# A change to a kernel

A Trainium2 kernel in Tile. Each change is traced through the code before it is run; then its result is given, and at the end why.

## The inputs

From the reference program:

~~~python
kernel_name = 'mk_conv_seq_d2_conv_nhwc512_17ea09'
~~~

The reference program's inputs, by name, type and shape:

~~~text
x: float32 [8, 32, 32, 512]
L0_conv_gn_scale: float32 [512]
L0_conv_gn_bias: float32 [512]
L0_conv_w_qkv: float32 [512, 1536]
L0_conv_b_qkv: float32 [1536]
L0_conv_w_out: float32 [512, 512]
L0_conv_b_out: float32 [512]
L1_conv_ln_g: float32 [512]
L1_conv_ln_b: float32 [512]
L1_conv_wq: float32 [512, 512]
L1_conv_bq: float32 [512]
L1_conv_wv: float32 [512, 512]
L1_conv_bv: float32 [512]
L1_conv_dw_w: float32 [512, 1, 7, 7]
L1_conv_dw_b: float32 [512]
L1_conv_pw_w: float32 [2, 512, 1, 1]
L1_conv_mq_w: float32 [512, 512]
L1_conv_mq_b: float32 [512]
L1_conv_mk_w: float32 [512, 512]
L1_conv_mk_b: float32 [512]
L1_conv_mv_w: float32 [512, 512]
L1_conv_mv_b: float32 [512]
L1_conv_mo_w: float32 [512, 512]
L1_conv_mo_b: float32 [512]
L1_conv_mlp_w: float32 [512, 512]
L1_conv_mlp_b: float32 [512]
~~~

## The kernel

This version passes the check below. Parts that the changes do not touch are left out, as marked.

~~~python
from contextlib import ExitStack
import concourse.bass as bass
import concourse.tile as tile
from concourse import mybir
from concourse.bass import ds, ts
from concourse.masks import make_identity
from concourse._compat import with_exitstack
F32 = mybir.dt.float32
I32 = mybir.dt.int32
AF = mybir.ActivationFunctionType
ALU = mybir.AluOpType
AX = mybir.AxisListType
PSUM = bass.MemoryType.PSUM
DRAM = bass.MemoryType.DRAM
P = 128
B = 8
H = W = 32
S = H * W
C = 512
NC = C // P
NT = S // P
QB = 512
NQB = S // QB
NQT = QB // P
NH = 8
HD = 64
NHP = NH // 2
GRP = 16
G = 16
NS = G * G
KS = 7
SQ = 32
NSQ = P // SQ
PADS = 2
PADW = W + 6
PADH = H + 5
class InOrder:
    class Engine:
        def __init__(self, tc, engine):
            self.tc, self.engine = tc, engine
        def __getattr__(self, name):
            op = getattr(self.engine, name)
            def issue(*args, **kwargs):
                return self.tc.keep_in_program_order(op(*args, **kwargs))
            return issue
    def __init__(self, tc):
        self.nc = tc.nc
        for name in ("tensor", "vector", "scalar", "gpsimd", "sync"):
            setattr(self, name, InOrder.Engine(tc, getattr(tc.nc, name)))
    def __getattr__(self, name):
        return getattr(self.nc, name)
class Attention:
# ... lines 53 to 72 stand in the diff
        if u["at"] == 0:
            self.sums = self.work.tile([P, NQT, 2], F32, tag="sums", name="sums", bufs=3)
        u["sums"] = self.sums
        sc = [self.ps_sc.tile([P, 2 * QB], F32, tag="sc", name="sc") for _ in range(2)]
        for i in range(n):
            for k0 in range(0, nk, QB):
                w = min(QB, nk)
                for h in range(2):
                    rows = ds(h * HD, HD)
                    nc.tensor.matmul(
                        sc[h][:, ds(i * nk + k0, w)],
                        lhsT=u["q"][rows, ts(i, P)],
                        rhs=u["k"][rows, ds(k0, w)],
# ... lines 86 to 88 left out
        nmax = [self.work.tile([P, NQT], F32, tag="nmax", name="nmax", bufs=6) for _ in range(2)]
        for h in range(2):
            nc.vector.tensor_reduce(
                nmax[h][:, 0:n], sc[h].rearrange("p (i k) -> p i k", i=n), AX.X, ALU.max, negate=True
            )
        es = []
        for h in range(2):
            e = self.work.tile([P, 2 * QB], F32, tag="e", name="e", bufs=2)
            for i in range(n):
                nc.scalar.activation(
                    e[:, ts(i, nk)], sc[h][:, ts(i, nk)], AF.Exp, bias=nmax[h][:, i : i + 1],
                    accum_out=u["sums"][:, u["at"] + i, h : h + 1],
# ... lines 101 to 125 stand in the diff
        if u["at"] == 0:
            self.av = self.ps_av.tile([P, QB], F32, tag="av", name="av")
        for j in range(nkt):
            for h in range(2):
# ... lines 130 to 143 stand in the diff
        nc.vector.reciprocal(rs, sums)
        self.rep = self.work.tile([P, QB], F32, tag="rep", name="rep", bufs=1)
        nc.vector.tensor_copy(
            self.rep.rearrange("p (n d) -> p n d", d=HD),
            rs.rearrange("p i h -> p (i h)").unsqueeze(2).to_broadcast([P, 2 * NQT, HD]),
        )
    def turn(self):
        nc = self.nc
        ps = self.ps_mm.tile([P, QB], F32, tag="mm", name="mm")
        for i in range(NQT):
            nc.tensor.transpose(ps[:, ts(i, P)], self.rep[:, ts(i, P)], self.ident)
        self.inv = self.work.tile([P, QB], F32, tag="inv", name="inv", bufs=1)
        nc.scalar.copy(self.inv, ps)
    def scale(self, out):
        self.nc.vector.tensor_tensor(out, self.av, self.inv, ALU.mult)
class MovedAttention(Attention):
    @staticmethod
    def by_blocks(keys):
        return keys.rearrange("p (j q s) -> p s j q", s=NSQ, q=SQ)
    def push(self, between=None, **u):
        es = self.scores(u)
        if between is not None:
            between()
        n = u["at"] % 2
        if n == 0:
            self.sq = self.work.tile([P, 2, NSQ, NT, 2, SQ], F32, tag="sq", name="sq")
        for h in range(2):
            self.nc.vector.transpose(
                self.sq[:, h, :, :, n, :],
                es[h].rearrange("p (s j q) -> p s j q", s=NSQ, q=SQ),
            )
        return self.moved() if n == 1 else None
    def moved(self):
        et = self.work.tile([P, 2, NSQ, NT, 2, SQ], F32, tag="et", name="et")
        for s in range(NSQ):
            for r in range(NSQ):
                self.nc.sync.dma_start(
                    et[ds(s, SQ, NSQ), :, r].rearrange("p h j n q -> p h (j n q)"),
                    self.sq[ts(r, SQ), :, s].rearrange("p h j n q -> p h (j n q)"),
                )
        return et
    def part(self, et, v, half):
        if half == 0:
            self.av = self.ps_av.tile([P, QB], F32, tag="av", name="av")
        av = self.av[:, ts(half, 2 * P)].rearrange("p (n r q) -> p r n q", n=2, q=SQ)
# ... lines 189 to 198 left out
def attention_then_deformable_attention(
# ... lines 200 to 214 left out
    dw_w: bass.AP,
    dw_b: bass.AP,
    pw_w: bass.AP,
    mq_w: bass.AP,
    mq_b: bass.AP,
    mk_w: bass.AP,
    mk_b: bass.AP,
    mv_w: bass.AP,
    mv_b: bass.AP,
    mo_w: bass.AP,
    mo_b: bass.AP,
    mlp_w: bass.AP,
    mlp_b: bass.AP,
    out: bass.AP,
):
# ... lines 230 to 232 left out
    const = ctx.enter_context(tc.tile_pool(name="const", bufs=1))
    dram = ctx.enter_context(tc.tile_pool(name="dram", bufs=1, space=DRAM))
    ps_mm = ctx.enter_context(tc.tile_pool(name="ps_mm", bufs=3, space=PSUM))
    ps_sc = ctx.enter_context(tc.tile_pool(name="ps_sc", bufs=2, space=PSUM))
    ps_av = ctx.enter_context(tc.tile_pool(name="ps_av", bufs=1, space=PSUM))
    ident = const.tile([P, P], F32, tag="ident", name="ident")
    make_identity(nc, ident)
    minus_half = const.tile([P, NC], F32, tag="minus_half", name="minus_half")
    nc.gpsimd.memset(minus_half, -0.5)
    mid = [dram.tile([S, C], F32, tag=f"mid{b}", name=f"mid{b}") for b in range(B)]
    hat_d = [dram.tile([P, NT, C], F32, tag=f"hat{b}", name=f"hat_d{b}") for b in range(B)]
    def mm_tile():
        return ps_mm.tile([P, QB], F32, tag="mm", name="mm")
    def by_chunk(w):
        return w.rearrange("(c p) o -> p c o", p=P)
    def load_w(pool, w, name):
        t = pool.tile([P, NC, w.shape[1]], F32, tag=name, name=name)
        nc.sync.dma_start(t, by_chunk(w))
        return t
    def load_cols(pool, v, name):
        t = pool.tile([P, v.shape[0] // P], F32, tag=name, name=name)
        with nc.allow_non_contiguous_dma(reason="a vector onto partitions"):
            nc.sync.dma_start(t, v.rearrange("(c p) -> p c", p=P))
        return t
    def load_row(pool, v, name):
# ... lines 258 to 264 stand in the diff
            for c in range(NC):
                nc.tensor.matmul(
                    ps[:, o : o + 1],
                    lhsT=w[:, c, ts(o, P)],
                    rhs=vec[:, c : c + 1],
# ... lines 270 to 276 stand in the diff
        ps = mm_tile()
        for c in range(NC):
            nc.tensor.matmul(
                ps, lhsT=rep[:, c, :], rhs=w[:, c, :], start=(c == 0), stop=(c == NC - 1)
            )
        nc.vector.tensor_tensor(dst, ps, dst, ALU.add)
    def rstd(dst, var, eps):
        nc.vector.tensor_scalar(dst, var, eps, None, ALU.add)
        nc.gpsimd.tensor_tensor(dst, dst, minus_half[:, 0 : dst.shape[1]], ALU.pow)
    def project(lhsT, rhs):
        ps = mm_tile()
        out = ps[:, 0 : rhs(0).shape[-1]]
        for c in range(NC):
            nc.tensor.matmul(out, lhsT=lhsT(c), rhs=rhs(c), start=(c == 0), stop=(c == NC - 1))
        return out
    due = []
    def at(place, step):
        due.append((place, len(due), step))
    def run_due(until):
        now = sorted(x for x in due if x[0] < until)
        due[:] = [x for x in due if x[0] >= until]
        for x in now:
            x[2]()
    o_first = dram.tile([P, NC, NS], F32, tag="o_first", name="o_first")
    def conv_pad(pad, ps, bq_row, half):
        nc.vector.tensor_tensor(
            pad[:, ds(3 + half * (H // 2), H // 2), ds(3, W)],
            ps.rearrange("p (i j) -> p i j", j=W),
            bq_row.rearrange("p (i j) -> p i j", j=W),
            ALU.add,
        )
    def conv_tap(acc, pad, dww, cb, u, v, part=None):
        tap = dww[:, cb, u * KS + v : u * KS + v + 1]
        src = pad[:, ds(u, G, 2), ds(v, G, 2)]
        acc = acc.rearrange("p (i j) -> p i j", j=G)
        first = u == 0 and v == 0
        if part is not None:
            to = acc if first else part().rearrange("p (i j) -> p i j", j=G)
            nc.scalar.activation(to, src, AF.Copy, scale=tap)
            if not first:
                nc.gpsimd.tensor_tensor(acc, to, acc, ALU.add)
        elif first:
            nc.vector.tensor_scalar(acc, src, tap, None, ALU.mult)
        else:
            nc.vector.scalar_tensor_tensor(acc, src, tap, acc, ALU.mult, ALU.add)
    with ExitStack() as l0:
        wp = l0.enter_context(tc.tile_pool(name="w0", bufs=1))
        work = l0.enter_context(tc.tile_pool(name="work0", bufs=2))
        nc = InOrder(tc)
        NX = 4
        xs = {}
        def load_x(b, t):
            if b < B:
                xs[b, t] = work.tile([P, C], F32, tag="x", name="x", bufs=NX)
# ... lines 331 to 353 left out
        nc.gpsimd.affine_select(
            out=g3, in_=g3, pattern=[[-GRP, ng], [0, GRP]], compare_op=ALU.is_ge,
            fill=0.0, base=0, channel_multiplier=1,
        )
        nc.gpsimd.affine_select(
            out=g3, in_=g3, pattern=[[GRP, ng], [0, GRP]], compare_op=ALU.is_ge,
            fill=0.0, base=GRP - 1, channel_multiplier=-1,
        )
        att = MovedAttention(nc, ident, ps_mm, ps_sc, ps_av, work)
        xTs, qkv = {}, {}
        def norm_steps(b, start):
            room = {}
            def turn(t):
# ... lines 367 to 375 left out
                blk, last = divmod(t, NQT)
# ... lines 377 to 379 left out
            def gather():
                mv = room["mv"] = work.tile([P, NC, 2], F32, tag="mv", name="mv")
                stats = room["stats"]
                for c in range(NC):
                    nc.vector.bn_aggr(mv[:, c, :], stats[:, c, :, :].rearrange("p s f -> p (s f)"))
# ... lines 385 to 399 left out
            def norm():
                xT, mu, rs = xTs[b], room["mu"], room["rs"]
                for c in range(NC):
                    nc.vector.tensor_scalar(
                        xT[:, c, :], xT[:, c, :], mu[:, c : c + 1], rs[:, c : c + 1],
                        ALU.subtract, ALU.mult,
                    )
# ... lines 407 to 412 left out
            def rows(name, w0, bias, blk):
                if blk == 0:
                    room[name] = work.tile([P, S], F32, tag=name, name=name)
                xT = xTs[b]
                ps = project(lambda c: wqkv[:, c, ds(w0, P)], lambda c: xT[:, c, ts(blk, QB)])
                out = room[name][:, ts(blk, QB)]
                if name == "k":
                    out = room[name].rearrange("p (s j q) -> p s j q", s=NSQ, q=SQ)
                    out, ps = out[:, :, ts(blk, NQT), :], att.by_blocks(ps)
                nc.scalar.activation(out, ps, AF.Identity, bias=bias)
# ... lines 423 to 445 left out
        def out_steps(b, attT, start, step, places=None):
# ... lines 447 to 450 left out
            def fetch(t):
                room[t] = work.tile([P, C], F32, tag="xr", name="xr", bufs=6)
                nc.gpsimd.dma_start(room[t], src[:, t, :])
            def add(t):
                nc.gpsimd.tensor_tensor(room[t], room[t], bout, ALU.add)
            def out(t):
                xr = room[t]
                ps = project(
                    lambda c: attT[c, t // NQT][:, ts(t % NQT, P)], lambda c: wout[:, c, :]
                )
                nc.vector.tensor_tensor(xr, ps, xr, ALU.add)
                to_mid.dma_start(dst[:, t, :], xr)
                stats = work.tile([P, 6], F32, tag="stats", name="stats1", bufs=2)
                mv = room["mv", t] = work.tile([P, 3], F32, tag="mv1", name="mv1", bufs=3)
                nc.vector.bn_stats(stats, xr)
                nc.vector.bn_aggr(mv[:, 0:2], stats)
                rstd(mv[:, 2:3], mv[:, 1:2], 1e-5)
            def norm(t):
                xr, mv = room[t], room["mv", t]
                hat = work.tile([P, C], F32, tag="hat", name="hat", bufs=3)
                nc.vector.tensor_scalar(
                    hat, xr, mv[:, 0:1], mv[:, 2:3], ALU.subtract, ALU.mult
                )
                nc.gpsimd.tensor_tensor(hat, hat, lng_row, ALU.mult)
                nc.gpsimd.tensor_tensor(hat, hat, lnb_row, ALU.add)
                to_hat.dma_start(hat_d[b][:, t, :], hat)
# ... lines 477 to 488 left out
            def scale():
                t = attT[hp, blk] = work.tile([P, QB], F32, tag="attT", name="attT", bufs=NQB * NHP)
                att.scale(t)
# ... lines 492 to 498 left out
        def first_conv(n):
            room = {"pad": {}, "o": {}}
            def fetch():
# ... lines 502 to 504 left out
                room["bq"] = wp.tile([P, C], F32, tag="bq_x", name="bq_x")
                nc.gpsimd.dma_start(room["bq"], bq.partition_broadcast(P))
                room["dww"] = wp.tile([P, NC, KS * KS], F32, tag="dww_x", name="dww_x")
# ... lines 508 to 510 left out
                part = work.tile([P, C], F32, tag="hat", name="part_x", bufs=3)
                o = work.tile([P, C], F32, tag="hat", name="o_x", bufs=3)
# ... lines 513 to 515 left out
            def fetch2():
                pads = wp.tile([P, NC, 3 * C], F32, tag="wqkv", name="pads_x")
# ... lines 518 to 525 left out
                    work.tile([P, C], F32, tag="xr", name="hat_x", bufs=6) for _ in range(2)
# ... lines 527 to 532 left out
            def fill(cb, par):
                hat = room["hat", cb][par]
                ps = project(lambda c: hat[:, ts(c, P)], lambda c: room["w"][c])
                conv_pad(room["pad"][cb], ps, room["bq"], par)
            def tap(cb, i, part):
                conv_tap(
                    room["o"][cb], room["pad"][cb], room["dww"], cb, i // KS, i % KS,
                    (lambda: room["part"][:, ts(i % 2, NS)]) if part else None,
                )
# ... lines 542 to 545 left out
            taps = KS * KS
# ... lines 547 to 554 left out
            for j in range(2 * taps):
                cb, i = divmod(j, taps)
                if j < 10:
                    place = n + 27.3 + 0.45 * j
                elif j < 26:
                    place = last_places(n + per, (j - 10) // 2)[2] + 0.02
                else:
                    place = n + per + 12
                at(place, lambda cb=cb + 2, i=i: tap(cb, i, False))
            at(n + per + 13, lambda: store(2))
            at(n + per + 13, lambda: store(3))
        per = NHP * NT
        norm_steps(0, -11)
        qkv_steps(0, 0, [-1] * 6)
        run_due(0)
        attT = {}
        for b in range(B):
            first = b * per
            for hp in range(NHP):
                at0 = first + hp * NT
                if hp + 1 < NHP:
                    qkv_steps(b, hp + 1, [at0 + p for p in (1.3, 1.6, 3.3, 5.3, 5.6, 7.3)])
                elif b + 1 < B:
                    qkv_steps(b + 1, 0, [at0 + p for p in (3.6, 4.3, 5.3, 5.6, 7.2, 7.4)])
                if hp + 2 == NHP and b + 1 < B:
                    norm_steps(b + 1, at0 + NT - 0.9)
                for qt in range(NT):
                    n = first + hp * NT + qt
                    if n % per == 0 and b > 0:
                        last, attT = attT, {}
                        out_steps(b - 1, last, n + 1.8, 1)
                    if n == B * per - per:
                        first_conv(n)
                    if qt == 0:
                        q, k, v = qkv.pop((b, hp))
                    et = att.push(
                        between=lambda n=n: run_due(n + 1),
                        tiles=1,
                        at=qt % NQT,
                        q=q[:, ts(qt, P)],
                        k=k,
                    )
                    if et is not None:
                        attention_out(attT, hp, qt, n + 3, et, att.sums, v)
        out_steps(B - 1, attT, 0, 0, [last_places(B * per, t) for t in range(NT)])
        run_due(B * per + 100)
    with ExitStack() as l1:
        nc = tc.nc
        def pool(name, bufs=1):
            return l1.enter_context(tc.tile_pool(name=name, bufs=bufs, reuse_waits="tile"))
        cv, late, late2, first, cvhat, raw, wp = (
            pool(n) for n in ("cv", "late", "late2", "first", "cvhat", "raw", "w2")
# ... lines 607 to 613 stand in the diff
        wqq = wp.tile([P, NC, C], F32, tag="wqq", name="wqq")
        bqq, bvk, bvv, bv_c, bq_c, lng, lnb = (
            wp.tile([P, NC], F32, tag=n, name=n)
            for n in ("bqq", "bvk", "bvv", "bv_c", "bq_c", "lng", "lnb")
        )
        dwb = cv.tile([P, NC], F32, tag="dwb", name="dwb")
        dww = cv.tile([P, NC, KS * KS], F32, tag="dww", name="dww")
        pww = cv.tile([P, NC, 2], F32, tag="pww", name="pww")
        def load_small():
            with nc.allow_non_contiguous_dma(reason="small vectors onto partitions"):
                for t, v in (
# ... lines 625 to 640 stand in the diff
        nc.gpsimd.iota(pid, pattern=[[0, 1]], base=0, channel_multiplier=1)
        nc.vector.tensor_scalar(rc[:, 0:1], pid, 4, None, ALU.logical_shift_right)
        nc.vector.tensor_scalar(rc[:, 1:2], pid, G - 1, None, ALU.bitwise_and)
        for h in range(2):
            nc.vector.tensor_copy(refs[:, h, :], rc)
        nc.vector.tensor_scalar(refs[:, 1, 0:1], refs[:, 1, 0:1], float(P // G), None, ALU.add)
        nc.vector.tensor_scalar(refs, refs, 0.5, 2.0 / G, ALU.add, ALU.mult)
        nc.vector.tensor_scalar(refs, refs, -1.0, None, ALU.add)
        pads = [cv.tile([P, PADH, PADW], F32, tag=f"pad{i}", name=f"pad{i}") for i in range(PADS)]
        for pad in pads:
            nc.gpsimd.memset(pad, 0.0)
        att = Attention(nc, ident, ps_mm, ps_sc, ps_av, work)
        smps = {}
        def prep():
            wT = cvhat.tile([P, 2, NC, C], F32, tag="hat", name="wT")
# ... lines 656 to 662 stand in the diff
                    nc.tensor.transpose(ps[:, ts(c, P)], w[:, c, ts(m, P)], ident)
                nc.scalar.copy(wT[:, k, m, :], ps)
            def product(dst, k, raw, i):
                ps = project(lambda m: wT[:, k, m, ts(i, P)], lambda m: raw[:, m, :])
                nc.scalar.copy(dst[:, i, :], ps)
            fetch(wv, "wv")
            fetch(mk_w, "mk")
            load_small()
            for m in range(NC):
                turn(wq_r, 0, m)
            for m in range(NC):
                turn(raws["wv"], 1, m)
            fetch(mv_w, "mv")
            for name, k, dst, bias, b_in in (
                ("mk", 1, wvk, bvk, bv_c), ("mv", 1, wvv, bvv, bv_c), ("mq", 0, wqq, bqq, bq_c)
# ... lines 678 to 748 stand in the diff
                return cv.tile([P, 4], dt, tag=name, name=name)
            co = small("co")
            vt.tensor_tensor(co, th, refs.rearrange("p h o -> p (h o)"), ALU.add)
            vt.tensor_scalar(co, co, 1.0, G / 2.0, ALU.add, ALU.mult)
            vt.tensor_scalar(co, co, 1.0, 0.5 * (W - 1), ALU.add, ALU.mult)
            ci = small("ci", I32)
            vt.tensor_copy(ci, co)
            cf = small("cf")
# ... lines 757 to 759 left out
            c2 = cv.tile([P, 2, 4], F32, tag="c2", name="c2")
            vt.tensor_tensor(c2[:, 0, :], cf, up, ALU.subtract)
            vt.tensor_scalar(c2[:, 1, :], c2[:, 0, :], 1.0, None, ALU.add)
            w2 = cv.tile([P, 2, 4], F32, tag="w2", name="w2")
            vt.tensor_tensor(w2[:, 1, :], co, c2[:, 0, :], ALU.subtract)
            vt.tensor_scalar(w2[:, 0, :], w2[:, 1, :], -1.0, 1.0, ALU.mult, ALU.add)
            cl = cv.tile([P, 2, 4], F32, tag="cl", name="cl")
            vt.tensor_scalar(cl, c2, 0.0, float(W - 1), ALU.max, ALU.min)
            inside = cv.tile([P, 2, 4], F32, tag="inside", name="inside")
            vt.tensor_tensor(inside, cl, c2, ALU.is_equal)
            vt.tensor_tensor(w2, w2, inside, ALU.mult)
            cl4 = cl.rearrange("p a (h o) -> p a h o", o=2)
            w4 = w2.rearrange("p a (h o) -> p a h o", o=2)
            wt = cv.tile([P, 4, 2], F32, tag="wt", name="wt")
            fi = cv.tile([P, 4, 2], F32, tag="fi", name="fi")
            for k in range(4):
                ax, ay = k % 2, k // 2
                vt.tensor_tensor(wt[:, k, :], w4[:, ax, :, 1], w4[:, ay, :, 0], ALU.mult)
                vt.scalar_tensor_tensor(
                    fi[:, k, :], cl4[:, ay, :, 0], float(W), cl4[:, ax, :, 1], ALU.mult, ALU.add
                )
            ii = cv.tile([P, 4, 2], I32, tag="ii", name="ii")
            vt.tensor_copy(ii, fi)
            return ii, wt
# ... lines 784 to 790 stand in the diff
            if hp == 0:
                keys[b] = late.tile([P, NHP, NS], F32, tag="keys", name="keys", bufs=2)
            ps = project(lambda c: wvk[:, c, ts(hp, P)], lambda c: sampled(b, c, 0, NS))
            nc.scalar.activation(keys[b][:, hp, :], ps, AF.Identity, bias=bvk[:, hp : hp + 1])
        def value_step(b, t):
            if t == 0:
                vals[b] = late2.tile([P, 2, C], F32, tag="vals", name="vals", bufs=2)
            ps = project(lambda c: sampled(b, c, t * P, P), lambda c: wvv[:, c, :])
            nc.scalar.copy(vals[b][:, t, :], ps)
        def query_step(hi, hp):
# ... lines 801 to 826 stand in the diff
            def turned(t):
                ps = mm_tile()
                for c in range(NC):
                    nc.tensor.transpose(ps[:, ts(c, P)], zn[t][:, ts(c, P)], ident)
# ... lines 831 to 907 stand in the diff
    "L0_conv_b_out", "L1_conv_ln_g", "L1_conv_ln_b", "L1_conv_wq", "L1_conv_bq", "L1_conv_wv",
    "L1_conv_bv", "L1_conv_dw_w", "L1_conv_dw_b", "L1_conv_pw_w", "L1_conv_mq_w", "L1_conv_mq_b",
    "L1_conv_mk_w", "L1_conv_mk_b", "L1_conv_mv_w", "L1_conv_mv_b", "L1_conv_mo_w",
    "L1_conv_mo_b", "L1_conv_mlp_w", "L1_conv_mlp_b",
]
_OUTS = [((B, H, W, C), "float32")]
def kernel(**inputs):
    import numpy as _np
# ... lines 916 to 921 left out
    for name in _INS:
        a = _np.ascontiguousarray(inputs[name])
        arrays[f"in_{name}_dram"] = a
        args.append(nc.dram_tensor(f"in_{name}_dram", a.shape, _mybir.dt.from_np(a.dtype), kind="ExternalInput").ap())
    for i, (shape, dtype) in enumerate(_OUTS):
        dt = _mybir.dt.from_np(_np.dtype(dtype))
        args.append(nc.dram_tensor(f"out_{i}_dram", shape, dt, kind="ExternalOutput").ap())
# ... lines 929 to 932 left out
~~~

## The check

Each version is built for the chip and then run in the instruction-level simulator with its race detector on. The run must end, and the outputs must be finite and agree with the reference within bounds. A version can fail by a data race, a semaphore race, a deadlock, NaN or inf, wrong values, a read of memory that it has not written, or a refusal by the build. The simulator fills memory that was never written with NaN and refuses most reads of bytes that still belong to an earlier tile. Tile gives a tile its slot at its first write; tiles of one tag take their slots in the order in which the code first writes them, while other ready work may be reordered; a deadlock over slots is found when the kernel is built.

## Change 1, to the kernel above

~~~diff
--- before.py
+++ after.py
@@ -53,20 +53,7 @@
     def __init__(self, nc, ident, ps_mm, ps_sc, ps_av, work):
         self.nc, self.ident, self.work = nc, ident, work
         self.ps_mm, self.ps_sc, self.ps_av = ps_mm, ps_sc, ps_av
-        self.pending = self.av = self.sums = None
-    def push(self, between=None, **u):
-        u["e"] = self.scores(u)
-        self.flush()
-        if between is not None:
-            between()
-        u["et"] = self.transposed(u)
-        self.pending = u
-    def flush(self):
-        if self.pending is not None:
-            u, self.pending = self.pending, None
-            self.product(u)
-            if u["out"] is not None:
-                self.divide(u["out"](), u["sums"])
+        self.av = self.sums = None
     def scores(self, u):
         nc, n = self.nc, u["tiles"]
         nk = 2 * QB // n
@@ -101,25 +88,19 @@
                 )
             es.append(e)
         return es
-    def transposed(self, u):
+    def transposed(self, u, h):
         nc, n = self.nc, u["tiles"]
         nk = 2 * QB // n
         blocks = [(i, j) for j in range(nk // P) for i in range(n)]
-        ets = []
-        for h in range(2):
-            et = self.work.tile([P, 2 * QB], F32, tag="et", name="et", bufs=2)
-            for half in range(2):
-                ps = self.ps_mm.tile([P, QB], F32, tag="mm", name="mm")
-                for s, (i, j) in enumerate(blocks[half * 4 : half * 4 + 4]):
-                    nc.tensor.transpose(
-                        ps[:, ts(s, P)], u["e"][h][:, ds(i * nk + j * P, P)], self.ident
-                    )
-                if half == 0:
-                    nc.vector.tensor_copy(et[:, ts(half, QB)], ps)
-                else:
-                    nc.scalar.copy(et[:, ts(half, QB)], ps)
-            ets.append(et)
-        return ets
+        et = self.work.tile([P, 2 * QB], F32, tag="et", name="et", bufs=2)
+        for half in range(2):
+            ps = self.ps_mm.tile([P, QB], F32, tag="mm", name="mm")
+            for s, (i, j) in enumerate(blocks[half * 4 : half * 4 + 4]):
+                nc.tensor.transpose(
+                    ps[:, ts(s, P)], u["e"][h][:, ds(i * nk + j * P, P)], self.ident
+                )
+            nc.scalar.copy(et[:, ts(half, QB)], ps)
+        u["et", h] = et
     def product(self, u):
         nc, n = self.nc, u["tiles"]
         nq, nkt = n * P, 2 * QB // n // P
@@ -130,14 +111,10 @@
                 nc.tensor.matmul(
                     self.av[ds(h * HD, HD), ds(u["at"] * P, nq)],
                     lhsT=u["v"](j, h),
-                    rhs=u["et"][h][:, ts(j, nq)],
+                    rhs=u["et", h][:, ts(j, nq)],
                     start=(j == 0),
                     stop=(j == nkt - 1),
                 )
-    def divide(self, out, sums):
-        self.share(sums)
-        self.turn()
-        self.scale(out)
     def share(self, sums):
         nc = self.nc
         rs = self.work.tile([P, NQT, 2], F32, tag="rs2", name="rs2", bufs=2)
@@ -258,7 +235,7 @@
         t = pool.tile([P, C], F32, tag=name, name=name)
         nc.sync.dma_start(t, v.partition_broadcast(P))
         return t
-    def add_cols(dst, w, vec):
+    def add_cols(dst, w, vec, on_scalar=False):
         n = dst.shape[1]
         ps = mm_tile()
         for o in range(n):
@@ -270,7 +247,12 @@
                     start=(c == 0),
                     stop=(c == NC - 1),
                 )
-        nc.vector.tensor_tensor(dst, ps[:, 0:n], dst, ALU.add)
+        if on_scalar:
+            for o in range(n):
+                col = dst[:, o : o + 1]
+                nc.scalar.activation(col, ps[:, o : o + 1], AF.Identity, bias=col)
+        else:
+            nc.vector.tensor_tensor(dst, ps[:, 0:n], dst, ALU.add)
     def add_row(pool, dst, w, vec):
         rep = pool.tile([P, NC, P], F32, tag="rep", name="rep_w", bufs=1)
         nc.vector.tensor_copy(rep, vec.unsqueeze(2).to_broadcast([P, NC, P]))
@@ -607,7 +589,6 @@
         )
         work = pool("work1", 2)
         nc = InOrder(tc)
-        pinned = nc.sync
         wq_r = load_w(first, wq, "wq_r")
         wvk = wp.tile([P, NC, C], F32, tag="wvk", name="wvk")
         wvv = wp.tile([P, NC, C], F32, tag="wvv", name="wvv")
@@ -625,16 +606,15 @@
                     (bvk, mk_b), (bv_c, bv), (bvv, mv_b), (bqq, mq_b), (bq_c, bq), (lng, ln_g),
                     (lnb, ln_b),
                 ):
-                    pinned.dma_start(t, v.rearrange("(c p) -> p c", p=P))
+                    nc.sync.dma_start(t, v.rearrange("(c p) -> p c", p=P))
         def load_conv():
             with nc.allow_non_contiguous_dma(reason="small vectors onto partitions"):
-                pinned.dma_start(dwb, dw_b.rearrange("(c p) -> p c", p=P))
-                pinned.dma_start(dww, dw_w.rearrange("(c p) a u v -> p c (a u v)", p=P))
+                nc.sync.dma_start(dwb, dw_b.rearrange("(c p) -> p c", p=P))
+                nc.sync.dma_start(dww, dw_w.rearrange("(c p) a u v -> p c (a u v)", p=P))
                 for o in range(2):
-                    pinned.dma_start(
+                    nc.sync.dma_start(
                         pww[:, :, o], pw_w[o].rearrange("(c p) a b -> p (c a b)", p=P)
                     )
-        nc = tc.nc
         refs = cv.tile([P, 2, 2], F32, tag="refs", name="refs")
         pid = cv.tile([P, 1], I32, tag="pid", name="pid")
         rc = cv.tile([P, 2], I32, tag="rc", name="rc")
@@ -656,7 +636,7 @@
             raws = {}
             def fetch(w, name):
                 raws[name] = raw.tile([P, NC, C], F32, tag="hat", name="raw", bufs=2)
-                pinned.dma_start(raws[name], by_chunk(w))
+                nc.sync.dma_start(raws[name], by_chunk(w))
             def turn(w, k, m):
                 ps = mm_tile()
                 for c in range(NC):
@@ -678,71 +658,75 @@
             ):
                 for i in range(NC):
                     product(dst, k, raws[name], i)
-                add_cols(bias, raws[name], b_in)
+                    if name == "mq" and i == 0:
+                        points(0)
+                add_cols(bias, raws[name], b_in, on_scalar=True)
                 if name == "mk":
                     fetch(mq_w, "mq")
-        def conv_steps(b, start, step):
-            room = {}
-            def fill(cb, par):
-                if (cb, par) == (0, 0):
-                    room["o"] = cv.tile([P, NC, NS], F32, tag="o", name="o")
-                hat = room["hat"]
-                ps = project(lambda c: hat[:, par * NC + c, ts(cb, P)], lambda c: wq_r[:, c, :])
-                conv_pad(pads[cb % PADS], ps, bq_row, par)
-            def taps(cb, u):
-                for v in range(KS):
-                    conv_tap(room["o"][:, cb, :], pads[cb % PADS], dww, cb, u, v)
-            def points():
-                o = room["o"]
+                if name == "mv":
+                    load_late()
+        chat, room = {}, {}
+        def conv_fetch(b):
+            chat[b] = cvhat.tile([P, NT, C], F32, tag="hat", name="hat")
+            nc.sync.dma_start(chat[b], hat_d[b][:, :, :])
+        def conv_out(b):
+            room[b, "o"] = cv.tile([P, NC, NS], F32, tag="o", name="o", bufs=2)
+        def fill(b, cb, par):
+            hat = chat[b]
+            room["ps"] = project(
+                lambda c: hat[:, par * NC + c, ts(cb, P)], lambda c: wq_r[:, c, :]
+            )
+        def fill_end(cb, par):
+            conv_pad(pads[cb % PADS], room["ps"], bq_row, par)
+        def tap(b, cb, i):
+            if (cb, i) == (0, 0):
+                conv_out(b)
+            conv_tap(room[b, "o"][:, cb, :], pads[cb % PADS], dww, cb, i // KS, i % KS)
+        def conv_gelu(b):
+            o = room[b, "o"]
+            for cb in range(NC):
+                nc.scalar.activation(o[:, cb, :], o[:, cb, :], AF.Gelu, bias=dwb[:, cb : cb + 1])
+        def offsets(b):
+            o = room[b, "o"]
+            ps = mm_tile()
+            for h in range(2):
                 for cb in range(NC):
-                    nc.scalar.activation(
-                        o[:, cb, :], o[:, cb, :], AF.Gelu, bias=dwb[:, cb : cb + 1]
+                    nc.tensor.matmul(
+                        ps[:, ts(h, 2)], lhsT=o[:, cb, ts(h, P)], rhs=pww[:, cb, :],
+                        start=(cb == 0), stop=(cb == NC - 1),
                     )
-                ps = mm_tile()
-                for h in range(2):
-                    for cb in range(NC):
-                        nc.tensor.matmul(
-                            ps[:, ts(h, 2)], lhsT=o[:, cb, ts(h, P)], rhs=pww[:, cb, :],
-                            start=(cb == 0), stop=(cb == NC - 1),
-                        )
-                th = cv.tile([P, 4], F32, tag="th", name="th")
-                nc.scalar.activation(th, ps[:, 0:4], AF.Tanh)
-                room["ii"], room["wt"] = corners(th)
-            def sample(h):
-                if h == 0:
-                    smps[b] = cv.tile([P, 2, C], F32, tag="smp", name="smp")
-                s = smps[b][:, h, :]
-                for k in range(4):
-                    row = cv.tile([P, C], F32, tag="row", name="row", bufs=4)
-                    nc.gpsimd.indirect_dma_start(
-                        out=row,
-                        out_offset=None,
-                        in_=mid[b][:, :],
-                        in_offset=bass.IndirectOffsetOnAxis(ap=room["ii"][:, k, h : h + 1], axis=0),
-                    )
-                    weight = room["wt"][:, k, h : h + 1]
-                    if k == 0:
-                        nc.vector.tensor_scalar(s, row, weight, None, ALU.mult)
-                    else:
-                        nc.vector.scalar_tensor_tensor(s, row, weight, s, ALU.mult, ALU.add)
-            def fetch():
-                room["hat"] = cvhat.tile([P, NT, C], F32, tag="hat", name="hat")
-                nc.sync.dma_start(room["hat"], hat_d[b][:, :, :])
-            def first():
-                room["o"] = cv.tile([P, NC, NS], F32, tag="o", name="o")
-                pinned.dma_start(room["o"], o_first[:, :, :])
-            place = start
-            at(start - 2 * step, fetch if b > 0 else first)
-            for cb in range(NC if b > 0 else 0):
-                for par in range(2):
-                    at(place - (1 - par) * 0.5 * step, lambda cb=cb, par=par: fill(cb, par))
-                for u in range(KS):
-                    place += step
-                    at(place, lambda cb=cb, u=u: taps(cb, u))
-                place += step / 2
-            at(place + step, points)
+            room["th"] = cv.tile([P, 4], F32, tag="th", name="th")
+            nc.scalar.activation(room["th"], ps[:, 0:4], AF.Tanh)
+        def targets(b):
+            room[b, "ii"], room[b, "wt"] = corners(room["th"])
+        def gather(b, h):
+            for k in range(4):
+                row = room["row", k] = cv.tile([P, C], F32, tag="row", name="row", bufs=4)
+                nc.gpsimd.indirect_dma_start(
+                    out=row,
+                    out_offset=None,
+                    in_=mid[b][:, :],
+                    in_offset=bass.IndirectOffsetOnAxis(ap=room[b, "ii"][:, k, h : h + 1], axis=0),
+                )
+        def sample(b, h):
+            if h == 0:
+                smps[b] = cv.tile([P, 2, C], F32, tag="smp", name="smp")
+            s = smps[b][:, h, :]
+            for k in range(4):
+                row, weight = room["row", k], room[b, "wt"][:, k, h : h + 1]
+                if k == 0:
+                    nc.vector.tensor_scalar(s, row, weight, None, ALU.mult)
+                else:
+                    nc.vector.scalar_tensor_tensor(s, row, weight, s, ALU.mult, ALU.add)
+        def points(b):
+            conv_out(b)
+            nc.sync.dma_start(room[b, "o"], o_first[:, :, :])
+            conv_gelu(b)
+            offsets(b)
+            targets(b)
             for h in range(2):
-                at(place + (3 + h) * step, lambda h=h: sample(h))
+                gather(b, h)
+                sample(b, h)
         def corners(th):
             vt = nc.vector
             def small(name, dt=F32):
@@ -784,7 +768,7 @@
         hat, keys, vals, queries, attH = {}, {}, {}, {}, {}
         def fetch_hat(hi):
             hat[hi] = raw.tile([P, NC, C], F32, tag="hat", name="hat_h", bufs=2)
-            (nc.sync if hi > 0 else pinned).dma_start(hat[hi], hat_d[hi // 2][:, ts(hi % 2, NC), :])
+            nc.sync.dma_start(hat[hi], hat_d[hi // 2][:, ts(hi % 2, NC), :])
         def sampled(b, c, s0, n):
             return smps[b][:, c % 2, ds(2 * s0 + c // 2, n, 2)]
         def key_step(b, hp):
@@ -801,26 +785,29 @@
             q = queries[hi, hp] = work.tile([P, QB], F32, tag="q", name="q")
             ps = project(lambda c: wqq[:, c, ts(hp, P)], lambda c: hat[hi][:, c, :])
             nc.scalar.activation(q, ps, AF.Identity, bias=bqq[:, hp : hp + 1])
-        def back_steps(hi, start, step):
+        def tmp(name, bufs):
+            return work.tile([P, C], F32, tag=name, name=name, bufs=bufs)
+        def back_steps(hi, start, step, tail=False):
             b, half = divmod(hi, 2)
             xs = mid[b].rearrange("(t p e) c -> e t p c", e=2, p=P)[half]
             outs = out_tok[b].rearrange("(t p e) c -> e t p c", e=2, p=P)[half]
-            z, zn, zT, res = {}, {}, {}, {}
-            def tmp(name, bufs):
-                return work.tile([P, C], F32, tag=name, name=name, bufs=bufs)
+            xr, z, zn, zT, res = {}, {}, {}, {}, {}
+            def fetch(t):
+                xr[t] = tmp("xr", 2)
+                nc.sync.dma_start(xr[t], xs[t])
+            def add(t):
+                nc.gpsimd.tensor_tensor(xr[t], xr[t], bo_row, ALU.add)
             def joined(t):
-                xr = tmp("xr", 2)
-                nc.sync.dma_start(xr, xs[t])
-                nc.gpsimd.tensor_tensor(xr, xr, bo_row, ALU.add)
                 ps = project(lambda c: attH[hi][:, c, ts(t, P)], lambda c: wo[:, c, :])
                 z[t] = tmp("z", 5)
-                nc.vector.tensor_tensor(z[t], ps, xr, ALU.add)
+                nc.vector.tensor_tensor(z[t], ps, xr[t], ALU.add)
                 stats = work.tile([P, 6], F32, tag="stats", name="stats")
-                mv = work.tile([P, 3], F32, tag="mv", name="mv")
+                mv = xr["mv", t] = work.tile([P, 3], F32, tag="mv", name="mv")
                 nc.vector.bn_stats(stats, z[t])
                 nc.vector.bn_aggr(mv[:, 0:2], stats)
                 rstd(mv[:, 2:3], mv[:, 1:2], 1e-5)
-                zn[t] = tmp("zn", 2)
+            def norm(t):
+                zn[t], mv = tmp("zn", 2), xr["mv", t]
                 nc.vector.tensor_scalar(
                     zn[t], z[t], mv[:, 0:1], mv[:, 2:3], ALU.subtract, ALU.mult
                 )
@@ -831,77 +818,115 @@
                 zT[t] = tmp("zT", 2)
                 nc.scalar.copy(zT[t], ps)
             def mlp(t):
-                ps = project(lambda c: zT[t][:, ts(c, P)], lambda c: wm[:, c, :])
+                res["ps", t] = project(lambda c: zT[t][:, ts(c, P)], lambda c: wm[:, c, :])
+            def biased(t):
                 res[t] = tmp("res", 3)
-                nc.vector.tensor_tensor(res[t], ps, bm_row, ALU.add)
-            def end(ts_):
-                for t in ts_:
-                    nc.scalar.activation(res[t], res[t], AF.Gelu)
-                for t in ts_:
-                    nc.gpsimd.tensor_tensor(res[t], res[t], z[t], ALU.add)
-                    nc.sync.dma_start(outs[t], res[t])
+                nc.vector.tensor_tensor(res[t], res["ps", t], bm_row, ALU.add)
+            def gelu(t):
+                nc.scalar.activation(res[t], res[t], AF.Gelu)
+            def end(t):
+                nc.gpsimd.tensor_tensor(res[t], res[t], z[t], ALU.add)
+                nc.gpsimd.dma_start(outs[t], res[t])
             for t in range(NC):
-                at(start + step * t, lambda t=t: joined(t))
-                at(start + step * (t + 1.5), lambda t=t: turned(t))
-                at(start + step * (t + 2), lambda t=t: mlp(t))
-            for t in (1, 3):
-                at(start + step * (t + 2.2), lambda t=t: end((t - 1, t)))
-        base = B * per
-        conv_steps(0, -30, 0.5)
+                n = start + step * t
+                places = (n - 0.7 * step, n + 0.05), (n + 0.46, n + 0.51), (n + 0.65, n + 0.72, n + 0.95)
+                if tail:
+                    places = (n - 0.7, n - 0.6), (n, n + 0.01), (n + 0.11, n + 0.12, n + 0.125)
+                steps = (fetch, add), (joined, norm), (turned, mlp, biased)
+                for place, what in zip(sum(places, ()), sum(steps, ())):
+                    at(place, lambda t=t, what=what: what(t))
+                if t % 2 == 1:
+                    for what, after in ((gelu, 1.25), (end, 1.27)):
+                        for i in (t - 1, t):
+                            at(n + (0.13 if tail else after), lambda i=i, what=what: what(i))
+        def unit_steps(n):
+            hi, hp = divmod(n, NHP)
+            b = hi // 2
+            u = dict(tiles=NQT, at=0, v=lambda j, h: vals[b][:, j, ds((2 * hp + h) * HD, HD)])
+            def scores():
+                u["q"], u["k"] = queries.pop((hi, hp)), keys[b][:, hp, :]
+                u["e"] = att.scores(u)
+            def scale():
+                if hp == 0:
+                    attH[hi] = work.tile([P, NHP, QB], F32, tag="attH", name="attH")
+                att.scale(attH[hi][:, hp, :])
+            at(n, scores)
+            at(n + 0.54, lambda: att.share(u["sums"]))
+            at(n + 0.56, lambda: att.transposed(u, 0))
+            at(n + 0.68, lambda: att.transposed(u, 1))
+            at(n + 0.9, att.turn)
+            at(n + 1.09, lambda: att.product(u))
+            at(n + 1.1, scale)
+            if n + 1 < 2 * B * NHP:
+                at(n + 0.17, lambda: query_step(*divmod(n + 1, NHP)))
+        def conv_steps(b):
+            last = 2 * NHP * b - NHP
+            each = 1 if b == 1 else 2
+            first = last - NC * each
+            if b > 1:
+                at(first - 2.45, lambda: conv_fetch(b))
+            for cb in range(NC):
+                for par in range(2):
+                    n, frac = divmod(par * each, 2)
+                    n = first + cb * each - each + (par if each == 2 else 0)
+                    frac = 0.49 if each == 2 or par == 0 else 0.75
+                    if (b, cb) == (2, 0):
+                        n, frac = first - 1, 0.49 + 0.3 * par
+                    at(n + frac, lambda cb=cb, par=par: fill(b, cb, par))
+                    at(n + frac + 0.04, lambda cb=cb, par=par: fill_end(cb, par))
+                taps = KS * KS
+                for i in range(taps):
+                    x = i * each / taps
+                    n, x = int(x), x % 1
+                    x = 0.26 + 0.2 * x / 0.45 if x < 0.45 else 0.57 + 0.36 * (x - 0.45) / 0.55
+                    at(first + cb * each + n + x, lambda cb=cb, i=i: tap(b, cb, i))
+            at(last + 0.24, lambda: conv_gelu(b))
+            at(last + 0.4, lambda: offsets(b))
+            at(last + 0.6, lambda: targets(b))
+            for h, (p0, p1) in enumerate(((0.8, 1.2), (1.21, 1.6))):
+                at(last + p0, lambda h=h: gather(b, h))
+                at(last + p1, lambda h=h: sample(b, h))
+            for hp, place in enumerate((2.6, 2.8, 3.6, 4.8)):
+                at(last + place, lambda hp=hp: key_step(b, hp))
+            for t, place in enumerate((3.8, 4.6)):
+                at(last + place, lambda t=t: value_step(b, t))
+        def load_late():
+            nonlocal bq_row, wo, wm, bo_row, bm_row
+            bq_row = load_row(wp, bq, "bq_row")
+            wo = load_w(late2, mo_w, "wo")
+            wm = load_w(late2, mlp_w, "wm")
+            bo_row = load_row(late, mo_b, "bo_row")
+            bm_row = load_row(late2, mlp_b, "bm_row")
+            load_conv()
+        def rows():
+            add_row(work, bo_row, wo, bvv)
+            add_row(work, bm_row, wm, lnb)
+        def scaled():
+            for c in range(NC):
+                nc.vector.tensor_scalar(wm[:, c, :], wm[:, c, :], lng[:, c : c + 1], None, ALU.mult)
+        bq_row = wo = wm = bo_row = bm_row = None
         prep()
-        nc = InOrder(tc)
-        bq_row = load_row(wp, bq, "bq_row")
-        wo = load_w(late2, mo_w, "wo")
-        wm = load_w(late2, mlp_w, "wm")
-        bo_row = load_row(late, mo_b, "bo_row")
-        bm_row = load_row(late2, mlp_b, "bm_row")
-        nc = tc.nc
-        load_conv()
-        run_due(base)
         fetch_hat(0)
+        conv_fetch(1)
+        fetch_hat(1)
         for hp in range(NHP):
             key_step(0, hp)
         for t in range(2):
             value_step(0, t)
         query_step(0, 0)
-        add_row(work, bo_row, wo, bvv)
-        add_row(work, bm_row, wm, lnb)
-        for c in range(NC):
-            nc.vector.tensor_scalar(wm[:, c, :], wm[:, c, :], lng[:, c : c + 1], None, ALU.mult)
+        at(0.35, rows)
+        at(0.36, scaled)
+        for n in range(2 * B * NHP):
+            unit_steps(n)
+        for b in range(1, B):
+            conv_steps(b)
         for hi in range(2 * B):
-            b, half = divmod(hi, 2)
-            first = base + NHP * hi
+            if hi > 1:
+                at(NHP * (hi - 1) - 1, lambda hi=hi: fetch_hat(hi))
             if hi + 1 < 2 * B:
-                at(first + 0.1, lambda hi=hi: fetch_hat(hi + 1))
-            if half == 0 and b + 1 < B:
-                conv_steps(b + 1, first + 0.1, 0.19)
-                for hp in range(NHP):
-                    at(first + 7.1 + 0.15 * hp, lambda b=b, hp=hp: key_step(b + 1, hp))
-                for t in range(2):
-                    at(first + 7.7 + 0.1 * t, lambda b=b, t=t: value_step(b + 1, t))
-            attH[hi] = None
-            for hp in range(NHP):
-                n = first + hp
-                nxt = (hi, hp + 1) if hp + 1 < NHP else (hi + 1, 0)
-                if nxt[0] < 2 * B:
-                    at(n + 0.5, lambda nxt=nxt: query_step(*nxt))
-                if hp == 0 and hi > 0:
-                    back_steps(hi - 1, n + 0.2, 0.8)
-                def out(hi=hi, hp=hp):
-                    if hp == 0:
-                        attH[hi] = work.tile([P, NHP, QB], F32, tag="attH", name="attH")
-                    return attH[hi][:, hp, :]
-                att.push(
-                    between=lambda n=n: run_due(n + 1),
-                    tiles=NQT,
-                    at=0,
-                    q=queries.pop((hi, hp)),
-                    k=keys[b][:, hp, :],
-                    v=lambda j, h, b=b, hp=hp: vals[b][:, j, ds((2 * hp + h) * HD, HD)],
-                    out=out,
-                )
-        att.flush()
-        back_steps(2 * B - 1, base + 8 * B, 0.1)
+                back_steps(hi, NHP * (hi + 1), 1)
+            else:
+                back_steps(hi, NHP * (hi + 1) + 0.2, 0.1, tail=True)
         run_due(float("inf"))
 _INS = [
     "x", "L0_conv_gn_scale", "L0_conv_gn_bias", "L0_conv_w_qkv", "L0_conv_b_qkv", "L0_conv_w_out",
~~~

### Trace

1. The hunks, in order.
- a. `Attention` loses `push`, `flush`, `pending`.
- b. `transposed` handles one head, evacuates both halves on ScalarE, tag `et` bufs=2, tag `mm`.
- c. `product` reads `u["et", h]`; `divide` goes.
- d. `add_cols` gains `on_scalar`: per-column activation from PSUM, bias equal to the output column.
- e. `pinned` and `nc = tc.nc` go: all of layer 1 is now issued through `InOrder`.
- f. `prep` calls `points(0)` and `load_late()`; the conv is split into steps; `o` gets bufs=2; `fill` keeps an `mm` tile until `fill_end`.
- g. `back_steps` is split (`xr` 2, `z` 5, `zn` 2, `zT` 2, `res` 3); the store moves to GpSimd.
- h. New `unit_steps`, `conv_steps`, `rows`, `scaled`, one final `run_due(inf)`.

2. Consequence of e. Every engine runs in program order, which after `prep` is sorted place order. A slot wait closes a cycle only where a tile's last access is not traced before a write that needs its slot. Each tag is tested for more live tiles than bufs in trace order.

3. Names in `prep`. The loop order is mk, mv, mq. `load_late()` runs after mv, so `dwb` and `pww` are loaded before `points(0)` at mq, i=0, reads them. `refs` is written above `prep`. `o_first` and `mid[0]` come from layer 0. Tag `hat` in `raw` (2 slots): wv, mk, then mv needs wv's slot, whose readers `turn(raws["wv"], 1, m)` precede it. mq is fetched after `add_cols` on mk. `fetch_hat(0)` and `fetch_hat(1)` take the slots of mv and mq, whose readers are all in `prep`. `conv_fetch(1)` takes the slot of `wT`, last read in `prep`.

4. `add_cols` on ScalarE. The input is PSUM, the bias a `[P,1]` SBUF column, the same form as in `key_step`. Each element computes ps + col into col, a single element per partition. The four groups in one bank each finish (`stop` at c=3) before the next `start`. The Trainium skill, page "PSUM — Partial Sum Buffer", states that a first matmul clears bits and not data, so finished columns survive.

5. Unit tiles. `e` (2): written at n, read at n+0.56 and n+0.68, before n+1. `et` (2): written at n+0.56 and n+0.68, read by `product` at n+1.09, before n+1.56. `inv` (1): written n+0.9, read n+1.1. `av` (1): n+1.09 to n+1.1. `rep` (1): n+0.54 to n+0.9; `rows` at 0.35 uses tag `rep` in `work` with bufs=1 and finishes both uses before 0.54. `q` (2): written n+0.17, read n+1. Heads 0 and 1 write partitions 0–63 and 64–127 of `av`, separate quadrants.

6. `attH` (2). attH[hi] is written at 4hi+1.1 through 4hi+4.1. The first `joined` is at 4hi+4.46, the last at 4hi+7.46; attH[hi+2] starts at 4hi+9.1. For the tail, hi=15: the last `scale` is at 64.1, `joined(0)` at 64.2.

7. `hat` in `raw`. `fetch_hat(hi)` sits at 4hi−5 and needs the slot of hat[hi−2]. Its last reader is `query_step(hi−2, 3)`, placed by unit 4(hi−2)+2 at 4hi−5.83. For hi=2: reader at 2.17, fetch at 3. The slot is free in time; first use of hat[2] is at 7.17.

8. Conv, b=1: last=4, each=1, first=0. Fills for cb are at cb−0.51 and cb−0.25; taps span cb+0.26 to cb+0.93. `pads[0]` is refilled for cb=2 at 1.53, after the taps of cb=0 end at 0.93; the taps running then use `pads[1]`. `bq_row` is loaded in `prep`.
b=2: last=12, first=4. `conv_fetch(2)` at 1.55 needs the only `cvhat` slot, and `fill(1,3,·)` reads chat[1] at 2.49 and 2.75, later in the trace. Does this close a cycle? The DMA holds the sync queue until the TensorE matmuls at 2.75 finish. Sync instructions traced between 1.55 and 2.75: none, since `fetch_hat(2)` is at 3 and the first `fetch(t)` of `back_steps` at 3.3. The matmuls up to 2.75 depend only on earlier sync loads. The DMA waits and then proceeds; the special case puts b=2's fills at 3.49 and 3.79. `hat = chat[b]` is keyed by b, so b=1 still names its own tile. The suspicion closes, provided `cvhat` keeps bufs=1 without further pinned dependence; the `pool` line gives it that.

9. Pads across batches. `fill_end(0,0)` for b=2 at 3.53 writes `pads[0]`, last read by b=1, cb=2 taps until 2.93. b=2, cb=1 fills at 4.49 and 5.49 write `pads[1]`, free since 3.93. cb=2 fills at 6.49, after cb=0 taps end at 5.93. For b=3: first=12, cb=0 fills at 10.49 and 11.49 while b=2, cb=3 reads `pads[1]`; `pads[0]` was last read at 9.93. `conv_fetch(3)` at 9.55 follows b=2's last fill at 9.49. b=7 repeats this with an offset of 32.

10. `o` (2): o(2) is first written at 4.26, o(1) is read until `offsets` at 4.4, hence two slots. o(3) at 12.26 replaces o(1). Growth is 4 KiB per partition; the total cannot be formed from the printed lines.

11. Sampling, b=1. `targets` 4.6, `gather` h=0 4.8, `sample` 5.2, `gather` h=1 5.21, `sample` 5.6: four `row` slots are each read before reuse. `smp` (1): smps[1] is read by key steps 6.6–8.8 and value steps 7.8, 8.6; smps[2] is written at 13.2. First uses: keys[1] hp=0 at 8, hp=3 written 8.8, read 11. vals[1] t=1 is written at 8.6, read by `product` at 9.09. keys[2] at 14.6 replaces keys[0], last read at 7; vals[2] at 15.8 replaces vals[0], last read at 8.09.

12. `mm` (3 banks). Held across steps: `fill` to `fill_end` (0.04, e.g. 2.75 to 2.79) and `mlp` to `biased` (n+0.72 to n+0.95). Allocations in that window at n=4..7, 6: `key_step` 6.8, `turn` 6.9, so three live at most; at n=7: `value_step` 7.8, `turn` 7.9; at n=8: `key_step` 8.8, `turn`. For b=1, fills at x.75 occur before any `mlp`; the fill at 3.79 likewise. Three slots suffice.

13. Back tiles. `xr`: written n−0.7, read n+0.46; the next at n+0.3, the one after at n+1.3: two live. `res` (3): t0 at s+0.95, t1 s+1.95, both ended at s+2.27; t2 s+2.95, t3 s+3.95, next t0 s+4.95, t2 and t3 ended at s+4.27. `z` stays below five. `scaled` at 0.36 follows `rows` and precedes the first `mlp` at 4.72.

14. Tail, start 64.2. `fetch` places are 63.5, 63.6, 63.7, 63.8; `joined` places are 64.2, 64.3, 64.4, 64.5. Four `xr` tiles with bufs=2, and hi=14's t=3 holds one until 63.46. xr(2) at 63.7 needs xr(0)'s slot, released by `joined(0)` at 64.2 on VectorE. As in step 8 the DMA may wait, but `add(2)` at 63.8 on GpSimd waits on that DMA and blocks the GpSimd queue. `joined(0)`'s `tensor_tensor` needs `add(0)` (63.6, ahead) and earlier VectorE work. VectorE between 63.8 and 64.2 runs only `scale` at 64.1, plus hi=14's `biased(3)` at 63.95; neither needs GpSimd. So xr(0) is released. `rstd` of t=0 on GpSimd at 64.2 sits behind `add(2)` and `add(3)` (63.9).

15. `add(3)` needs xr(3), which needs xr(1)'s slot, released by `joined(1)` at 64.3 on VectorE. Ahead of it on VectorE is `norm(0)` at 64.21, which reads `mv[:, 2:3]` from the GpSimd `pow` of `rstd` at 64.2. That `pow` is queued behind `add(3)`. Cycle: `add(3)` → DMA xr(3) → release of xr(1) → VectorE `joined(1)` → behind `norm(0)` → `pow` → behind `add(3)`. Both queues are pinned by `InOrder`, and `fetch` in `back_steps` shows `tmp("xr", 2)`.

16. Weighing. Steps 3–13 close. The cycle of step 15 holds on every schedule, given that `keep_in_program_order` pins each engine's order. A deadlock over slots is found at build, so the forecast is a deadlock.

Verdict before the run: it deadlocks (chance of passing: 12 in 100).

### Result

The version deadlocked.

~~~text
DeadlockException: Deadlock detected!
Tile xr_24074 (needed by I-24075, InstDMACopy from kernel.py::44) is waiting for a slot of tag 'xr' (without tag= or offset=, a tile's tag is its name) of pool 'work1' (bufs=2); all of that tag's slots are held by xr_24043, xr_24067.
If the tiles on a line above must be live at the same time, raise bufs= for their tag or give some of them another tag.
  line 954, in kernel: with _tile.TileContext(nc) as tc:
~~~

## Trying a fix

Step 15 names this fault. By the counted lines between the tail's fetches, `xr_24074` is `xr[3]`, `I-24075` its load, and the holders `xr_24043` and `xr_24067` are `xr[1]` and `xr[2]`. Later fetches and adds for t = 2 and 3 break the cycle without a third slot.

~~~diff
--- before.py
+++ after.py
@@ -832,5 +832,6 @@
                 places = (n - 0.7 * step, n + 0.05), (n + 0.46, n + 0.51), (n + 0.65, n + 0.72, n + 0.95)
                 if tail:
-                    places = (n - 0.7, n - 0.6), (n, n + 0.01), (n + 0.11, n + 0.12, n + 0.125)
+                    early = (n - 0.7, n - 0.6) if t < 2 else (n - 0.15, n - 0.05)
+                    places = early, (n, n + 0.01), (n + 0.11, n + 0.12, n + 0.125)
                 steps = (fetch, add), (joined, norm), (turned, mlp, biased)
                 for place, what in zip(sum(places, ()), sum(steps, ())):
~~~

The loads of `xr[2]` and `xr[3]` move to 64.25 and 64.35, after `joined(0)` at 64.2 and `joined(1)` at 64.3. Their adds at 64.35 and 64.45 follow the `pow` of t = 0 and 1 on GpSimd. No space is added, and the tail's `z`, `zn`, `zT` and `res` close on recounting. A fault elsewhere, hidden because the build stopped, is the remaining risk. Chance of passing: 86 in 100.

The patched version passed the check.

The check passes, which bears out the cycle of step 15 and shows no second fault behind it; the patched version was not run on a chip. The patch cures the fault. It gives up the early loads of `xr[2]` and `xr[3]` in the tail and keeps those of t = 0 and 1. A third `xr` buffer in `fetch` is another place to mend, which no run tested.

## Why change 1 failed

The rule is in the code: after `nc = InOrder(tc)` each engine keeps the traced order, so a slot must not wait for a read that stands, through another engine, behind the write that needs the slot. Before the change `joined` allocated, loaded, added to and read its `xr` tile itself, so that read was always traced before the next tile's load.

On a chip. The build stops while the instructions are being ordered, so no program exists and nothing reaches a chip.

The trace in hindsight. Steps 14 and 15 decided it, and their places and order recount correctly. Step 14's list of VectorE work between 63.8 and 64.2 stands, since `conv_steps` places its last step at 56.8 (b=7, last=52). The tap ends of x.93 in steps 8 and 9 are upper bounds: the last tap of a chunk falls at x.92 for b=1 and at x.90 for later batches, which changes no order. Step 8 rested on the printed `pool` line, which gives `cvhat` bufs=1; step 10 formed no space total. The patched version keeps `conv_fetch(2)` at 1.55, `o` with bufs=2 and the ScalarE `add_cols`, so the passing run settles steps 4, 8 and 10 for the build and the simulator. The trace named no second fault, and the run showed none.

To carry over. When a schedule with engines pinned to program order gets a compressed tail with its own offsets, count the live tiles of each tag at the tail's step size. Where a write comes before the read that frees its slot, follow every consumer of that write through each pinned queue and look for a cycle.
